# A change to a kernel

A Trainium2 kernel in raw Bass. Each change is traced through the code before it is run; then its result is given, and at the end why.

## The inputs

The reference program's inputs, by name, type and shape:

~~~text
x: float32 [625, 1024]
src: int32 [20000]
dst: int32 [20000]
edge_type_2: int32 [20000]
L0_gnn_ln_weight: float32 [1024]
L0_gnn_W_rel: float32 [2, 1024, 286]
L0_gnn_W_root: float32 [1024, 286]
L0_gnn_conv_bias: float32 [286]
L0_gnn_wo_weight: float32 [286, 1024]
L0_ffn_rW: float32 [1024, 8]
L0_ffn_rb: float32 [8]
L0_ffn_W1: float32 [8, 1024, 256]
L0_ffn_b1: float32 [8, 256]
L0_ffn_W2: float32 [8, 256, 1024]
L0_ffn_b2: float32 [8, 1024]
L0_ffn_sW1: float32 [2, 1024, 256]
L0_ffn_sb1: float32 [2, 256]
L0_ffn_sW2: float32 [2, 256, 1024]
L0_ffn_sb2: float32 [2, 1024]
~~~

## The kernel

This version passes the check below. Parts that the changes do not touch are left out, as marked.

~~~python
import concourse.bass as bass
from concourse import mybir
from contextlib import ExitStack
F32 = mybir.dt.float32
F32R = mybir.dt.float32r
F16 = mybir.dt.float16
I32 = mybir.dt.int32
U32 = mybir.dt.uint32
ALU = mybir.AluOpType
ACT = mybir.ActivationFunctionType
AX = mybir.AxisListType
class Tally:
    def __init__(self, sem):
        self.sem, self.n, self.off = sem, 0, 0
    def mark(self, ins):
        ins.then_inc(self.sem, 1)
        self.n += 1
        return self.n + self.off
    def now(self):
        return self.n + self.off
def program(nc, x, src, dst, rel, ln_w, w_rel, w_root, conv_b, wo, rw, rb, w1, b1, w2, b2, sw1, sb1, sw2, sb2, out):
    N, D = x.shape
    E = src.shape[0]
    R, _, F = w_rel.shape
    NE, _, HID = w1.shape
    NS = sw1.shape[0]
    NX = NE + NS
    P = 128
    T = -(-N // P)
    rows = [min(P, N - t * P) for t in range(T)]
    KD = D // P
    KH = HID // P
    NP = 628
    NL = NP // 2
    CE = 125
    CG = 4
# ... lines 37 to 51 stand in the diff
    DH = D // 2
    TOPK = 2
    NT = (TOPK * N + NE * (P - 1)) // P
# ... lines 55 to 58 left out
    with ctx:
        def sb(name, shape, dt=F32):
            return ctx.enter_context(nc.sbuf_tensor(name, shape, dt))
        def sem(name):
            return ctx.enter_context(nc.semaphore(name))
        xt = sb("xt", [P, 2, KD, NP], F32R)
        y_acc = sb("y_acc", [P, T, D])
        ident = sb("ident", [P, P])
        W_REL, W_ROOT, W_O = R * KD * F, KD * F, KF * D
        UNIT = KD * HID
# ... lines 69 to 97 left out
        big = sb("big", [P, max(T * R * ND, 6 * D)])
        h0 = [big[:, i * D:(i + 1) * D] for i in range(2)]
        xn = [big[:, (2 + i) * D:(3 + i) * D] for i in range(2)]
        dst_i, rel_i = (big[0:G, 5 * D + i * EG:5 * D + (i + 1) * EG].bitcast(I32) for i in range(2))
        assert 5 * D + 2 * EG <= big.shape[1]
        lnw_row = big[:, 4 * D:5 * D]
        a_t = big[:, 0:T * R * ND].rearrange("p (s r d) -> p s r d", s=T, r=R)
# ... lines 105 to 108 left out
        SLOT = KD * F
        raw = sb("raw", [P, 2 * SLOT])
        slot = [raw[:, i * SLOT:(i + 1) * SLOT] for i in range(2)]
# ... lines 112 to 115 left out
        sw2_raw = sb("sw2_raw", [P, UNIT])[:, :]
        h_in_at = D + 2 * HID + T * (P + NT)
        h_in = [tile[:, h_in_at + i * HID:h_in_at + (i + 1) * HID] for i in range(2)]
        assert h_in_at + 2 * HID <= KF * D
        xrow = nc.dram_tensor("xrow", [N, D], F32).ap()
        yrow = nc.dram_tensor("yrow", [NT * P, D], F32).ap()
        HF = F + 2
        h_at = {0: SLOT - 2 * R * HF, 1: SLOT - R * HF, 2: 0, 3: SLOT, 4: SLOT + R * HF}
# ... lines 124 to 149 stand in the diff
        rb_row = sb("rb_row", [P, NE])
        b1_rows = sb("b1_rows", [NS * KH, P])
        b1_t = sb("b1_t", [P, NS * KH])
        b1_sb = sb("b1_sb", [NE, HID])
        b1_tile = sb("b1_tile", [P, KH, NT])
        zeros = sb("zeros", [1, 512], F16)
        st = sb("st", [P, 2, 6])
        mv = sb("mv", [P, T, 2])
        rstd = sb("rstd", [P, T])
        minus_half = sb("minus_half", [P, 1])
        rstd_1 = sb("rstd_1", [P, T])
# ... lines 161 to 173 stand in the diff
        top = sb("top", [P, T, 8])
        top_i = sb("top_i", [P, T, 8], U32)
        top_f = sb("top_f", [P, T, 2])
# ... lines 177 to 187 left out
        before = sb("before", [P, P], F16)
        iota_p = sb("iota_p", [P, P], F16)
        iota_t = sb("iota_t", [P, NT])
        ones_f = sb("ones_f", [P, NT])
# ... lines 192 to 213 left out
        ps = [ctx.enter_context(nc.psum_tensor(f"ps{i}", [P, 2, 512], F32)) for i in range(4)]
# ... lines 215 to 220 left out
        s_small = sem("s_small")
# ... lines 222 to 230 left out
        s_const = sem("s_const")
        s_hi = sem("s_hi")
        s_lo = sem("s_lo")
        s_v = sem("s_v")
# ... lines 235 to 243 stand in the diff
        s_rms = sem("s_rms")
        s_h0 = sem("s_h0")
        s_xh = sem("s_xh")
        s_n = sem("s_n")
# ... lines 248 to 258 stand in the diff
        s_hs = sem("s_hs")
        s_agg = sem("s_agg")
# ... lines 261 to 269 left out
        s_rw = sem("s_rw")
# ... lines 271 to 320 left out
        def _(sp):
# ... lines 322 to 345 left out
            for part in range(3):
                sp.dma_start(b2_raw[part * B_GAP:part * B_GAP + NE, :], b2).then_inc(s_b2, 16)
                sp.dma_start(b2_raw[part * B_GAP + NE:part * B_GAP + NX, :], sb2).then_inc(s_b2, 16)
            def keep_x3(t):
                sp.wait_ge(s_x3, t + 1)
                for at, n in row_parts(rows[t]):
                    sp.dma_start(xrow[t * P + at:t * P + at + n, :], x3[t % 2][at:at + n, :]).then_inc(s_x3d[t % 2], 16)
# ... lines 353 to 372 left out
            def load_first_w2(e):
                sp.wait_ge(s_lo, U_SW1 + NS - e)
                sp.dma_start(slot[e][:, 0:UNIT].rearrange("p (k n) -> p k n", k=KH), w2v[e]).then_inc(s_sp[e], 16)
# ... lines 376 to 385 left out
            for i in range(NT):
# ... lines 387 to 391 left out
                sp.dma_start(big[:, bass.ds(ring * UNIT, UNIT)].rearrange("p (k n) -> p k n", k=KD),
                             w1v[bass.ds(e, 1)].rearrange("e p k n -> (e p) k n"), cond=new).then_inc(s_w1[i % 2], 16)
                if i >= 2:
                    sp.wait_ge(r_w2lo, i - 1)
                sp.dma_start(raw[:, bass.ds(ring * SLOT, UNIT)].rearrange("p (k n) -> p k n", k=KH),
                             w2v[bass.ds(e, 1)].rearrange("e p k n -> (e p) k n"), cond=new).then_inc(s_w2[i % 2], 16)
                if i == 7:
                    load_sw2(1)
            for t in range(T):
                sp.wait_ge(f_acc, 4 * t + 4)
# ... lines 402 to 408 stand in the diff
                     (kf2(slot[1], KD), rel_hl[0][:, 1], rel_hl[1][:, 1]),
                     (kf2(slot[0], KD), root_hl[0], root_hl[1]),
                     (wo_raw[0], wo_hl[0][0:FK, 0:2], wo_hl[1][0:FK, 0:2]),
                     (wo_raw[1], wo_hl[0][0:frows[2], 2], wo_hl[1][0:frows[2], 2])]
        def unit_lo(eng, n):
# ... lines 414 to 443 stand in the diff
            k.mark(pool.memset(xt[:, :, :, N:NP].bitcast(F32), 0.0))
            k.mark(pool.memset(gate[:, :, :], 0.0))
            k.mark(pool.memset(minus_half[:, :], -0.5))
            k.mark(pool.memset(ones_h[:, :], 1.0))
            k.mark(pool.memset(ones_f[:, :], 1.0))
            k.mark(pool.memset(before[:, :], 1.0))
            k.mark(pool.iota(iota_p[:, :], [[1, P]], base=0, channel_multiplier=0,
                             allow_small_or_imprecise_dtypes=True))
            k.mark(pool.iota(iota_t[:, :], [[1, NT]], base=0, channel_multiplier=0,
                             allow_small_or_imprecise_dtypes=True))
            k.mark(pool.iota(token[:, :], [[P, T]], base=0, channel_multiplier=1,
                             allow_small_or_imprecise_dtypes=True))
# ... lines 456 to 462 stand in the diff
            k.mark(pool.affine_select(out=ident[:, :], in_=ident[:, :], compare_op=ALU.not_equal, fill=1.0,
                                      base=0, pattern=[[-1, P]], channel_multiplier=1))
            assert k.n == N_CONST
            own = Tally(s_p)
            pool.wait_ge(s_const, N_CONST)
            def row_scale(t, n):
# ... lines 469 to 477 left out
                pool.tensor_scalar(nmr[0:r, t:t + 1], mv[0:r, t, 0:1], rstd[0:r, t:t + 1], -1.0,
                                   ALU.mult, ALU.mult).then_inc(s_ln, 1)
            row_scale(0, 0)
            for t in range(T):
# ... lines 482 to 485 left out
                own.mark(pool.tensor_scalar(rms[0:r, t:t + 1], sumsq[0:r, t:t + 1], 1.0 / D, 1e-6,
                                            ALU.mult, ALU.add))
# ... lines 488 to 493 stand in the diff
            for t in range(T):
# ... lines 495 to 501 stand in the diff
                pool.tensor_scalar(y_acc[0:r, t, :], y_acc[0:r, t, :], rstd_1[0:r, t:t + 1], nmr[0:r, t:t + 1],
                                   ALU.mult, ALU.add).then_inc(s_xh, 1)
# ... lines 504 to 517 left out
            for k in range(2 * T):
# ... lines 519 to 521 left out
                pool.indirect_dma_start(cg[k % NCG], None, yrow, bass.IndirectOffsetOnAxis(at_i[:, j, t:t + 1], 0)) \
                    .then_inc(s_cg[k % NCG], 16)
        def unit_views(e, second):
            return (kf2(sw2_raw, KH), *sw2_hl[e]) if second else (kf2(slot[1 - e][:, 0:UNIT], KD), *sw1_hl[e])
# ... lines 526 to 537 stand in the diff
            return bank[:, 0, 0:F], [[(0, bank[:, 1, 0:F + 1])],
                                     [(0, bank[:, 1, F + 1:512]), (cut, bank[:, 0, F:2 * F + 1 - cut])]]
# ... lines 540 to 544 left out
        def _(act):
            v = Tally(s_a)
            for to, frm in ((dst_i, dst), (rel_i, rel), (src_i, src)):
                act.dma_start(to, frm.rearrange("(p e) -> p e", e=EG)).then_inc(s_edge, 16)
            act.dma_start(b1_rows[:, :], sb1.rearrange("e (m p) -> (e m) p", p=P)).then_inc(s_b1, 16)
            act.dma_start(b1_sb[:, :], b1).then_inc(s_b1, 16)
            def split_rows(t, n):
                act.wait_ge(s_xr, n + 1)
                act.activation(xt[:, 0, :, t * P:t * P + rows[t]],
                               ps_rows(n)[:, :, 0:rows[t]], ACT.Copy).then_inc(s_xhi, 1)
            def unit_hi(n):
                raw_v, hi_v, _ = gnn_units[n]
                if n < 3:
                    act.wait_ge(s_raw[n % 2], 16 * (n // 2 + 1))
                else:
                    act.wait_ge(s_wo[n - 3], 16 * (1 if n == 3 else len(row_parts(frows[2]))))
                    act.wait_ge(s_h, T)
                act.activation(hi_v, raw_v, ACT.Copy).then_inc(s_hi, 1)
            def h_out(t):
                act.wait_ge(s_h, t + 1)
                act.wait_ge(s_lo, 3)
                act.activation(h_rel[t][0:rows[t], :, 0:F], ps[h_bank(t)][0:rows[t], :, 0:F], ACT.Copy).then_inc(s_hs, 1)
            for s in range(T + 1):
                if s < T:
                    t, r = s, rows[s]
                    act.wait_ge(s_ln, t + 1)
                    if t >= 2:
                        act.wait_ge(s_xr, t - 1)
                        act.wait_ge(s_n, t - 1)
                    v.mark(act.activation(h0[t % 2][0:r, :], y_acc[0:r, t, :], ACT.Identity,
                                          bias=nmr[0:r, t:t + 1], scale=rstd[0:r, t:t + 1]))
                    act.wait_ge(s_a, v.n)
                    act.activation(xn[t % 2][0:r, :], h0[t % 2][0:r, :], ACT.Square,
                                   accum_out=sumsq[0:r, t:t + 1]).then_inc(s_h0, 1)
                if s == 1:
                    unit_hi(0)
                if s >= 1:
# ... lines 582 to 629 stand in the diff
                    act.wait_ge(s_sw2, 16 * (e + 1))
                else:
                    act.wait_ge(s_raw[1 - e], 16 * (2 + (e == 1)))
                act.activation(hi_v, raw_v, ACT.Copy).then_inc(s_hi, 1)
            def rows_out(t):
                r = rows[t]
                act.wait_ge(s_ln, T + t + 1)
                if t >= 2:
                    act.wait_ge(s_xr, T + t - 1)
                    act.wait_ge(s_x3d[t % 2], 16 * (t // 2))
                act.activation(x3[t % 2][0:r, :], y_acc[0:r, t, :], ACT.Identity,
                               bias=nmr[0:r, t:t + 1], scale=rstd[0:r, t:t + 1]).then_inc(s_x3, 1)
# ... lines 642 to 668 left out
            act.activation(g_t.rearrange("p (a n) -> p a n", a=2), ps[0][0:2 * NE, :, 0:NL],
                           ACT.Copy).then_inc(s_gts, 1)
            act.wait_ge(s_gd, 1)
            act.activation(ge[:, :], gd[:, :], ACT.Exp).then_inc(s_ge, 1)
            def hidden(q):
                act.wait_ge(f_h, q + 1)
                if q < 2:
                    act.wait_ge(s_x3d[q], 16 * sum(len(row_parts(rows[t])) for t in range(q, T, 2)))
                    act.wait_ge(s_xr, 2 * T)
                else:
                    act.wait_ge(f_lo, q - 1)
                act.activation(g_sb[q % 2].rearrange("p (a n) -> p a n", a=2), hidden_bank(q)[:, :, 0:NL],
                               ACT.Gelu, bias=b1_t[:, q:q + 1]).then_inc(f_g, 1)
            def hidden_hi(q):
                act.wait_ge(f_m, q + 1)
                act.activation(ht_hl[0][:, q, :], g_sb[q % 2], ACT.Copy).then_inc(f_hi, 1)
# ... lines 685 to 690 left out
            def tile_gelu(i):
# ... lines 692 to 696 left out
                for m in range(KH):
                    ins = act.activation(h_act[i % 2][:, m, :], ps[3][:, i % 2, m * P:(m + 1) * P], ACT.Gelu,
                                         bias=b1_tile[:, m, i:i + 1])
# ... lines 700 to 706 left out
            def w2_hi(i, ring):
# ... lines 708 to 710 left out
                act.activation(w2_hl[i % 2][0], raw[:, bass.ds(ring * SLOT, UNIT)].rearrange("p (k n) -> p k n", k=KH),
                               ACT.Copy).then_inc(r_w2hi, 1)
# ... lines 713 to 728 left out
            for i in range(NT):
# ... lines 730 to 739 left out
                if i == 5:
                    act.wait_ge(s_b2, 96)
                    act.activation(b2_hl, b2_raw, ACT.Copy).then_inc(s_b2hi, 1)
        @block.vector
        def _(dve):
            v = Tally(s_v)
            def step(ins):
                v.mark(ins)
                dve.wait_ge(s_v, v.n)
            dve.wait_ge(s_const, N_CONST)
# ... lines 750 to 757 left out
            def split_rows_lo(t, n):
                dve.wait_ge(s_xhi, n + 1)
# ... lines 760 to 788 stand in the diff
                    stats(s + 1, s + 1, s_x[s + 1], 16 * len(row_parts(rows[s + 1])))
                if s in (3, 4):
                    unit_lo(dve, s - 3)
                t = s - 1
                if 0 <= t < T:
# ... lines 794 to 797 left out
                    dve.scalar_tensor_tensor(xn[t % 2][0:r, :], h0[t % 2][0:r, :], rms[0:r, t:t + 1],
                                             lnw_row[0:r, :], ALU.mult, ALU.mult).then_inc(s_n, 1)
                t = s - 2
# ... lines 801 to 830 stand in the diff
            def split_lo(e, second):
                raw_v, hi_v, lo_v = unit_views(e, second)
                dve.wait_ge(s_hi, (U_SW2 if second else U_SW1) + e + 1)
                dve.tensor_tensor(lo_v, raw_v, hi_v.bitcast(F32), ALU.subtract).then_inc(s_lo, 1)
            dve.wait_ge(s_convb, 16)
            for s in range(T + 2):
                t = s - 1
                if 0 <= t < T:
                    dve.wait_ge(s_yhi, t + 1)
                    for k in range(KF):
                        f, r = frows[k], rows[t]
                        ins = dve.tensor_tensor(yt_hl[1][0:f, k, 0:r], ps[2 + t % 2][0:f, 1, k * P:k * P + r],
# ... lines 843 to 849 left out
                if s < T:
# ... lines 851 to 868 left out
                    dve.scalar_tensor_tensor(z_sb[0:r, :], e_sb[0:r, :], -1.0, z_sb[0:r, :],
                                             ALU.add, ALU.add).then_inc(s_y, 1)
                t = s - 1
                if 0 <= t < T:
# ... lines 873 to 875 left out
                    dve.tensor_tensor(y_acc[0:r, t, :], y_acc[0:r, t, :],
                                      ps[0][0:r, :, :].rearrange("p a n -> p (a n)"), ALU.add).then_inc(s_x2, 1)
# ... lines 878 to 923 left out
            for j in range(2):
                ins = dve.tensor_tensor(hot_hi[:, j * T:(j + 1) * T, :], hot_hi[:, j * T:(j + 1) * T, :],
# ... lines 926 to 1005 left out
            for i in range(NT):
# ... lines 1007 to 1014 left out
                if i == 5:
                    dve.wait_ge(s_b2hi, 1)
                    dve.tensor_tensor(b2_hl[2 * B_GAP:KB], b2_raw[2 * B_GAP:KB, :], b2_hl[2 * B_GAP:KB].bitcast(F32),
                                      ALU.subtract).then_inc(s_b2lo, 1)
            dve.wait_ge(s_wt, 1)
            dve.tensor_copy(w_t[:, 0:N], ps[1][0:KB, :, :].rearrange("p a n -> p (a n)")[:, 0:N]).then_inc(s_wts, 1)
            def add_routed(k):
# ... lines 1022 to 1025 left out
                dve.scalar_tensor_tensor(y_acc[0:r, t, :], cg[k % NCG][0:r, :], pr[0:r, j, t:t + 1], y_acc[0:r, t, :],
                                         ALU.mult, ALU.add).then_inc(f_acc, 1)
            def add_block(b):
# ... lines 1029 to 1031 left out
                dve.tensor_tensor(y_acc[0:rows[t], t, h * DH:(h + 1) * DH], y_acc[0:rows[t], t, h * DH:(h + 1) * DH],
                                  ps[2 + b % 4 // 2][0:rows[t], b % 2, :], ALU.add).then_inc(f_acc, 1)
# ... lines 1034 to 1037 left out
        def _(pe):
            def hilo(out_ap, parts, start=True, stop=True):
                n = 3 * len(parts)
                k = 0
                for (lh, ll), (rh, rl) in parts:
                    for a, b in ((lh, rh), (lh, rl), (ll, rh)):
# ... lines 1044 to 1061 stand in the diff
                pe.wait_ge(ready, t + 1)
                if n >= 2:
                    pe.wait_ge(s_xlo, n - 1 if n < T else n)
                for k in range(KD):
                    ins = pe.transpose(ps_rows(n)[:, k, 0:rows[t]], source[t % 2][0:rows[t], k * P:(k + 1) * P],
                                       ident[0:rows[t], 0:rows[t]])
# ... lines 1068 to 1077 stand in the diff
                            [((xt[:, 0, k, cols], xt[:, 1, k, cols]), (rel_hl[0][:, r, k], rel_hl[1][:, r, k]))
# ... lines 1079 to 1090 stand in the diff
                    for r in range(R):
# ... lines 1092 to 1101 stand in the diff
                    ins = hilo(ps[h_bank(t)][0:rows[t], r, 0:F],
                               [((xt[:, 0, k, cols], xt[:, 1, k, cols]), (rel_hl[0][:, r, k], rel_hl[1][:, r, k]))],
# ... lines 1104 to 1141 stand in the diff
                cols = slice(t * P, t * P + rows[t])
                return hilo(agg_views(t)[0], [((xt[:, 0, k, cols], xt[:, 1, k, cols]), (root_hl[0][:, k], root_hl[1][:, k]))
                                       for k in range(KD)], start=whole, stop=whole)
            def aggregate(t, r, tiles, start=True, stop=True):
                cols = slice(t * P, t * P + rows[t])
# ... lines 1147 to 1169 left out
            def gates(a):
                for k in range(KD):
                    for n in range(2):
                        ins = pe.matmul(ps[0][0:2 * NE, a, 0:NL], rw_hl[:, k, :, :].rearrange("p a e -> p (a e)"),
                                        xt[:, n, k, a * NL:(a + 1) * NL],
                                        start=(k == 0 and n == 0), stop=(k == KD - 1 and n == 1))
                return ins
            def up_half(e, m, a):
                return hilo(hidden_bank(KH * e + m)[:, a, 0:NL],
                            [((sw1_hl[e][0][:, k, m * P:(m + 1) * P], sw1_hl[e][1][:, k, m * P:(m + 1) * P]),
# ... lines 1180 to 1191 stand in the diff
                if s >= 2:
                    rows_t(x3, s_x3, s - 2, T + s - 2)
                aggregate(s, 1, slot0 + slot1).then_inc(s_agg, 1)
# ... lines 1195 to 1220 left out
            pe.wait_ge(s_rw, 2)
# ... lines 1222 to 1234 left out
            for t in range(T + 1):
                o = ps[1][:, 1, t * NE:(t + 1) * NE]
                last = min(t, T - 1)
# ... lines 1238 to 1341 left out
def kernel(**inputs):
# ... lines 1343 to 1347 left out
    for name in INS:
        a = np.ascontiguousarray(inputs[name])
        arrays[f"in_{name}"] = a
        args.append(nc.dram_tensor(f"in_{name}", a.shape, mybir.dt.from_np(a.dtype), kind="ExternalInput").ap())
# ... lines 1352 to 1354 left out
~~~

## The check

Each version is built for the chip and then run in the instruction-level simulator with its race detector on. The run must end, and the outputs must be finite and agree with the reference within bounds. A version can fail by a data race, a semaphore race, a deadlock, NaN or inf, wrong values, a read of memory that it has not written, or a refusal by the build. The simulator fills memory that was never written with NaN and refuses most reads of bytes that still belong to an earlier tile. The race detector takes semaphore waits and drains, with what follows from them, as order. Queue order serves between TensorE's matmuls and transposes, except in the row-tile case below; on another engine it does not order a compute instruction's write after an earlier compute instruction's read, whatever the distance. It also counts as data races, when nothing orders them, two engines on one PSUM bank and 32-partition quadrant, reads included; two matmuls from different row tiles of one tiling mode into one bank and quadrant; and two Pool instructions in which different Q7 cores both read or both write the same 16 partitions, the cores being counted from each operand's start partition. A wait on an engine's compute instruction covers its earlier compute instructions. Most reads of SBUF or PSUM bytes last written under another tensor's name are refused, padding included.

## Change 1, to the kernel above

~~~diff
--- before.py
+++ after.py
@@ -37,15 +37,12 @@
     EG = CG * CE
     G = E // EG
     assert G * EG == E
-    H_PARTS = 4
-    assert H_PARTS <= G
-    KEYS = R * N
-    WK = 126
-    WD = WK // R
-    NW = -(-KEYS // WK)
-    ND = NW * WD
-    assert NW * WK <= 2048
-    NSRC = T * P
+    assert G <= P
+    WD = 20
+    ND = N + WD
+    NW = -(-N // WD)
+    NM = T * R * WD
+    assert NM <= 512 and NW * WD <= ND and P <= 256 and NM < 2048
     FK = 96
     KF = -(-F // FK)
     frows = [min(FK, F - k * FK) for k in range(KF)]
@@ -124,26 +121,31 @@
         assert T == len(h_at) and 3 * R * HF <= SLOT and SLOT - 2 * R * HF >= D
         h_rel = [raw[:, h_at[t]:h_at[t] + R * HF].rearrange("p (r f) -> p r f", r=R) for t in range(T)]
         work = sb("work", [P, 2 * D])
-        src_i = work[0:G, 0:EG].bitcast(I32)
-        key_f = work[0:G, EG:2 * EG]
-        src_f = work[0:G, 2 * EG:3 * EG]
-        hot_at = CG * WK // 2
-        key_hot = work[0:CE, 0:hot_at].bitcast(F16).rearrange("p (c k) -> p c k", c=CG)
-        src_hot = [work[0:CE, hot_at + c * NSRC // 2:hot_at + (c + 1) * NSRC // 2].bitcast(F16) for c in range(CG)]
-        dif_at = hot_at + CG * NSRC // 2
-        key_dif = work[0:CE, dif_at:dif_at + CG * WK // 2].bitcast(F16).rearrange("p (c k) -> p c k", c=CG)
-        assert dif_at + CG * WK // 2 <= 2 * D
+        dst_f, lo_f, hr_f = (work[0:G, i * EG:(i + 1) * EG] for i in range(3))
+        hi_i = work[0:G, 3 * EG:4 * EG].bitcast(I32)
+        src_i = sw2_raw[0:G, 0:EG].bitcast(I32)
+        N_SH, N_MH = 8, 5
+        src_hot = [sw2_raw[0:CE, i * P * CG // 2:(i + 1) * P * CG // 2].bitcast(F16)
+                   .rearrange("p (k c) -> p k c", c=CG) for i in range(N_SH)]
+        key_hot = [work[0:CE, i * NM * CG // 2:(i + 1) * NM * CG // 2].bitcast(F16)
+                   .rearrange("p (k c) -> p k c", c=CG) for i in range(N_MH)]
+        assert N_SH * P * CG // 2 <= UNIT and N_MH * NM * CG // 2 <= 2 * D
         x3 = [work[:, i * D:(i + 1) * D] for i in range(2)]
         y_out = [work[:, i * D:(i + 1) * D] for i in range(2)]
         g_sb = [work[:, i * NP:(i + 1) * NP] for i in range(2)]
         late = sb("late", [P, D])
-        iota = late[:, 0:NW * WK // 2].bitcast(F16)
+        iota_s = late[:, 0:P * CG // 2].bitcast(F16).rearrange("p (k c) -> p k c", c=CG)
+        iota_m = late[:, P * CG // 2:(P + NM) * CG // 2].bitcast(F16).rearrange("p (k c) -> p k c", c=CG)
         b2_raw = late[0:KB, :]
         mid = sb("mid", [P, 3 * F])
         z_sb, m_sb, e_sb = (mid[:, i * F:(i + 1) * F] for i in range(3))
         g_t = mid[0:2 * NE, 0:NP]
-        key_t = mid[0:CE, 0:CG * G].rearrange("p (j g) -> p j g", j=CG)
-        src_t = mid[0:CE, CG * G:2 * CG * G].rearrange("p (j g) -> p j g", j=CG)
+        EC = CG * G
+        lo_t = mid[0:CE, 0:EC // 2].bitcast(F16).rearrange("p (g c) -> p g c", c=CG)
+        v_t = mid[0:CE, EC // 2:EC].bitcast(F16).rearrange("p (g c) -> p g c", c=CG)
+        hr_t, far_t, off_t, in_t = (mid[0:CE, (1 + i) * EC:(2 + i) * EC].rearrange("p (g c) -> p g c", c=CG)
+                                    for i in range(4))
+        assert 5 * EC <= 3 * F
         bias_row = sb("bias_row", [P, F])
         rw_sb = sb("rw_sb", [P, KD, NE])
         rw_hl = sb("rw_hl", [P, KD, 2, NE], F32R)
@@ -161,13 +163,16 @@
         nmr = sb("nmr", [P, T])
         sumsq = sb("sumsq", [P, T])
         rms = sb("rms", [P, T])
-        kmm = sb("kmm", [G, 2])
-        kmm_b = sb("kmm_b", [G, 2, NW])
-        first_key = sb("first_key", [NW, 1])
-        last_key = sb("last_key", [NW, 1])
-        down, up, act_a, act_b = (late[0:NW, D - (i + 1) * G:D - i * G] for i in range(4))
-        rng = sb("rng", [NW, 4])
-        win = sb("win", [1, 2 * NW], I32)
+        ends = sb("ends", [G, 2])
+        d0_rows = sb("d0_rows", [G, P])
+        over = sb("over", [G, 1])
+        d0_b = sb("d0_b", [CE, G])
+        d0_i = sb("d0_i", [1, G], I32)
+        far_n = sb("far_n", [1, 2], I32)
+        far_f = sb("far_f", [1, 2])
+        w_base = sb("w_base", [CE, 1])
+        far_d, far_m, far_u = (sb(f"far_{n}", [CE, CG]) for n in "dmu")
+        far_v = sb("far_v", [CE, CG], F16)
         cnt = sb("cnt", [P, R])
         inv = sb("inv", [P, R])
         gate = sb("gate", [P, T, NE])
@@ -235,9 +240,8 @@
         s_a = sem("s_a")
         s_kf = sem("s_kf")
         s_kt = sem("s_kt")
-        s_rng = sem("s_rng")
-        s_rt = sem("s_rt")
-        s_win = sem("s_win")
+        s_grp = sem("s_groups")
+        s_az = sem("s_azero")
         s_ln = sem("s_ln")
         s_p = sem("s_p")
         s_mv = sem("s_mv")
@@ -248,11 +252,13 @@
         s_xr = sem("s_xr")
         s_xhi = sem("s_xhi")
         s_xlo = sem("s_xlo")
-        s_hot = [sem(f"s_hot{u}") for u in range(2)]
-        s_used = [sem(f"s_used{u}") for u in range(2)]
-        s_dif = [sem(f"s_dif{u}") for u in range(2)]
-        s_eq = [sem(f"s_eq{u}") for u in range(2)]
-        s_c = sem("s_c")
+        s_hot = sem("s_hot")
+        s_cnt = sem("s_counted")
+        s_add = sem("s_added")
+        s_fh = sem("s_farhot")
+        s_fc = sem("s_farcount")
+        s_fw = sem("s_farwindow")
+        s_far = sem("s_far")
         s_ones = sem("s_ones")
         s_at = sem("s_at")
         s_h = sem("s_h")
@@ -402,7 +408,7 @@
                 for at, n in row_parts(rows[t]):
                     sp.dma_start(out[t * P + at:t * P + at + n, :], y_acc[at:at + n, t, :]).then_inc(s_out, 16)
             sp.wait_ge(s_out, 16 * sum(len(row_parts(r)) for r in rows))
-        N_CONST = 21
+        N_CONST = 19
         def kf2(v, n):
             return v.rearrange("p (k n) -> p k n", k=n)
         gnn_units = [(kf2(slot[0], KD), rel_hl[0][:, 0], rel_hl[1][:, 0]),
@@ -414,30 +420,18 @@
             raw_v, hi_v, lo_v = gnn_units[n]
             eng.wait_ge(s_hi, n + 1)
             eng.tensor_tensor(lo_v, raw_v, hi_v.bitcast(F32), ALU.subtract).then_inc(s_lo, 1)
-        def next_regs(eng, w, window=None, needs_first=True):
-            if w + 1 == NW:
-                return None
-            first = eng.value_load(win[0:1, w + 1:w + 2], min_val=0, max_val=G - H_PARTS) if needs_first else None
-            number = eng.value_load(win[0:1, NW + w + 1:NW + w + 2], min_val=H_PARTS, max_val=G)
-            return first, number, 0 if window is None else window[2] + window[1]
-        def group_of(first, j):
-            return nc.s_assert_within(
-                first + j, 0, G - 1, skip_runtime_bounds_check_because=
-                "first + number is the end of the window's range, at most G whatever the keys are")
+        def far_loops(eng):
+            return (eng.value_load(far_n[0:1, 0:1], min_val=1, max_val=NW),
+                    eng.value_load(far_n[0:1, 1:2], min_val=1, max_val=G))
         @block.gpsimd
         def _(pool):
             k = Tally(s_const)
             k.mark(pool.memset(ident[:, :], 0.0))
-            k.mark(pool.iota(iota, [[1, NW * WK]], base=0, channel_multiplier=0,
+            k.mark(pool.iota(iota_s, [[1, P], [0, CG]], base=0, channel_multiplier=0,
                              allow_small_or_imprecise_dtypes=True))
-            k.mark(pool.iota(first_key[:, :], [[0, 1]], base=0, channel_multiplier=WK,
+            k.mark(pool.iota(iota_m, [[1, NM], [0, CG]], base=1, channel_multiplier=0,
                              allow_small_or_imprecise_dtypes=True))
-            k.mark(pool.iota(last_key[:, :], [[0, 1]], base=WK - 1, channel_multiplier=WK,
-                             allow_small_or_imprecise_dtypes=True))
-            k.mark(pool.iota(down, [[-1, G]], base=G, channel_multiplier=0,
-                             allow_small_or_imprecise_dtypes=True))
-            k.mark(pool.iota(up, [[1, G]], base=1, channel_multiplier=0,
-                             allow_small_or_imprecise_dtypes=True))
+            k.mark(pool.memset(w_base[:, :], -float(WD)))
             k.mark(pool.iota(e_idx[:, :], [[1, NE]], base=0, channel_multiplier=0,
                              allow_small_or_imprecise_dtypes=True))
             k.mark(pool.memset(zeros[:, :], 0.0))
@@ -456,7 +450,7 @@
             k.mark(pool.iota(e_row[:, :], [[0, 1]], base=0, channel_multiplier=1,
                              allow_small_or_imprecise_dtypes=True))
             k.mark(pool.memset(w_sb[:, :, :], 0.0))
-            pool.wait_ge(s_const, 14)
+            pool.wait_ge(s_const, 12)
             k.mark(pool.affine_select(out=before[:, :], in_=before[:, :], compare_op=ALU.is_ge, fill=0.0,
                                       base=-1, pattern=[[1, P]], channel_multiplier=-1))
             pool.wait_ge(s_const, 1)
@@ -488,6 +482,16 @@
                 pool.wait_ge(s_p, own.n)
                 pool.tensor_tensor(rms[0:r, t:t + 1], rms[0:r, t:t + 1], minus_half[0:r, :],
                                    ALU.pow).then_inc(s_rms, 1)
+            last = (T - 1) % 2
+            pool.wait_ge(s_kt, 1)
+            pool.memset(big[:, 5 * D:], 0.0).then_inc(s_az, 1)
+            pool.wait_ge(s_n, T - 1)
+            pool.memset(h0[1 - last], 0.0).then_inc(s_az, 1)
+            pool.wait_ge(s_xr, T - 1)
+            pool.memset(xn[1 - last], 0.0).then_inc(s_az, 1)
+            pool.wait_ge(s_xr, T)
+            for v in (h0[last], xn[last], lnw_row):
+                pool.memset(v, 0.0).then_inc(s_az, 1)
             pool.wait_ge(s_lo, 2)
             unit_lo(pool, 2)
             pool.wait_ge(s_lo, 3)
@@ -495,7 +499,7 @@
                 pool.memset(h_rel[t][:, :, F:HF], 1.0).then_inc(s_ones, 1)
             for n in range(3, NG):
                 unit_lo(pool, n)
-            pool.wait_ge(s_c, NW)
+            pool.wait_ge(s_at, 1)
             pool.memset(late[:, :], 0.0).then_inc(s_z, 1)
             for t in range(T):
                 r = rows[t]
@@ -526,12 +530,10 @@
         def h_bank(t):
             return 3 - t % 2
         h_steps = [(t, r, k) for t in range(2, T) for r in range(R) for k in range(KD)]
-        h_slots = H_PARTS * (NW - 2)
-        def steps_of(slot):
-            return h_steps[len(h_steps) * slot // h_slots:len(h_steps) * (slot + 1) // h_slots]
-        def tiles_done(w):
-            return [t for part in range(H_PARTS) for t, r, k in steps_of(H_PARTS * (w - 1) + part)
-                    if (r, k) == (R - 1, KD - 1)] if 1 <= w <= NW - 2 else []
+        def steps_of(g):
+            return h_steps[len(h_steps) * g // G:len(h_steps) * (g + 1) // G]
+        def count_bank(n):
+            return ps[n % 4 // 2][:, n % 2, 0:NM]
         def agg_views(t):
             bank = ps[2 + t % 2][0:rows[t]]
             cut = 512 - (F + 1)
@@ -582,48 +584,15 @@
                     split_rows(s - 1, s - 1)
                 if s in (1, 4):
                     unit_hi(1 + s // 4)
-                if s == T - 1:
-                    act.wait_ge(s_win, 1)
-                    window_next = next_regs(act, -1)
                 if s == 2:
                     act.wait_ge(s_bt, 1)
                     act.activation(b1_t[:, :], ps[2][:, 1, 0:NS * KH], ACT.Copy).then_inc(s_b1t, 1)
-            act.wait_ge(s_n, T)
-            def window_difs(w, window):
-                first, number, before = window
-                with act.Fori(0, number) as j:
-                    group = group_of(first, j)
-                    for h in range(2):
-                        act.wait_ge(s_eq[h], before + j + 1)
-                        for c in (2 * h, 2 * h + 1):
-                            ins = act.activation(key_dif[:, c, :], iota[0:CE, w * WK:(w + 1) * WK], ACT.Identity,
-                                                 bias=key_t[:, c, bass.ds(group, 1)], scale=-1.0)
-                        ins.then_inc(s_dif[h], 1)
-            def window_out(w):
-                u = w % 2
-                act.wait_ge(s_c, w + 1)
-                act.activation(a_t[:, 0:T - 1, :, w * WD:(w + 1) * WD],
-                               ps[u][:, 0, 0:(T - 1) * WK].rearrange("p (s d r) -> p s r d", s=T - 1, r=R),
-                               ACT.Copy)
-                act.activation(a_t[:, T - 1, :, w * WD:(w + 1) * WD],
-                               ps[u][:, 1, 0:WK].rearrange("p (d r) -> p r d", r=R), ACT.Copy).then_inc(s_at, 1)
-                for t in tiles_done(w):
-                    h_out(t)
-            for w in range(NW):
-                window, window_next = window_next, next_regs(act, w, window_next)
-                window_difs(w, window)
-                if w == 0:
-                    h_out(0)
-                    h_out(1)
-                else:
-                    window_out(w - 1)
-                if w == NW - 1:
-                    unit_hi(3)
-                    unit_hi(4)
-                if w == NW - 2:
-                    act.wait_ge(s_small, 32)
-                    act.activation(rw_hl[:, :, 0, :], rw_sb[:, :, :], ACT.Copy).then_inc(s_rw, 1)
-            window_out(NW - 1)
+            for t in range(T):
+                h_out(t)
+            act.wait_ge(s_small, 32)
+            act.activation(rw_hl[:, :, 0, :], rw_sb[:, :, :], ACT.Copy).then_inc(s_rw, 1)
+            unit_hi(3)
+            unit_hi(4)
             def split_hi(e, second):
                 raw_v, hi_v, _ = unit_views(e, second)
                 if second:
@@ -760,29 +729,36 @@
                 cols = slice(t * P, t * P + rows[t])
                 dve.tensor_tensor(xt[:, 1, :, cols], ps_rows(n)[:, :, 0:rows[t]],
                                   xt[:, 0, :, cols].bitcast(F32), ALU.subtract).then_inc(s_xlo, 1)
-            def ranges():
+            def groups():
                 dve.wait_ge(s_kt, 1)
-                dve.tensor_copy(key_t, ps[2][0:CE, 0, 0:CG * G].rearrange("p (j g) -> p j g", j=CG))
-                step(dve.tensor_copy(src_t, ps[2][0:CE, 0, CG * G:2 * CG * G].rearrange("p (j g) -> p j g", j=CG)))
-                kmin, kmax = ps[3][0:NW, 0, 0:G], ps[3][0:NW, 0, G:2 * G]
-                step(dve.tensor_scalar(act_a, kmax, first_key[:, :], None, ALU.is_ge))
-                step(dve.scalar_tensor_tensor(act_a, kmin, last_key[:, :], act_a, ALU.is_le, ALU.mult))
-                step(dve.tensor_tensor(act_b, act_a, down, ALU.mult))
-                step(dve.tensor_tensor(act_a, act_a, up, ALU.mult))
-                step(dve.tensor_reduce(rng[:, 0:1], act_b, AX.X, ALU.max))
-                step(dve.tensor_reduce(rng[:, 1:2], act_a, AX.X, ALU.max))
-                step(dve.tensor_scalar(rng[:, 2:3], rng[:, 0:1], -1.0, float(G), ALU.mult, ALU.add))
-                step(dve.tensor_scalar(rng[:, 2:3], rng[:, 2:3], float(G - H_PARTS), None, ALU.min))
-                step(dve.tensor_tensor(rng[:, 3:4], rng[:, 1:2], rng[:, 2:3], ALU.subtract))
-                dve.tensor_scalar(rng[:, 3:4], rng[:, 3:4], float(H_PARTS), None, ALU.max).then_inc(s_rng, 1)
+                parts = [ps[2][0:CE, 0, n * EC:(n + 1) * EC].rearrange("p (c g) -> p g c", c=CG) for n in range(3)]
+                dst_p, lo_p, hr_p = parts
+                d0_v = d0_b[:, :].rearrange("p (g a) -> p g a", a=1).to_broadcast([CE, G, CG])
+                v.mark(dve.tensor_copy(d0_b[:, :], ps[3][0:CE, 0, 0:G]))
+                v.mark(dve.tensor_copy(hr_t, hr_p))
+                step(dve.tensor_scalar(far_f[:, :], ps[3][0:1, 0, G:G + 2], 1.0, None, ALU.min))
+                v.mark(dve.tensor_scalar(far_n[:, 0:1], far_f[:, 0:1], float(NW - 1), 1.0, ALU.mult, ALU.add))
+                v.mark(dve.tensor_scalar(far_n[:, 1:2], far_f[:, 1:2], float(G - 1), 1.0, ALU.mult, ALU.add))
+                v.mark(dve.tensor_copy(d0_i[:, :], d0_b[0:1, :]))
+                v.mark(dve.tensor_copy(lo_t, lo_p))
+                step(dve.tensor_tensor(off_t, dst_p, d0_v, ALU.subtract))
+                v.mark(dve.tensor_scalar(in_t, off_t, float(WD), None, ALU.is_ge))
+                step(dve.scalar_tensor_tensor(hr_t, hr_t, float(WD), off_t, ALU.mult, ALU.add))
+                step(dve.scalar_tensor_tensor(far_t, dst_p, 1e3, in_t, ALU.add, ALU.mult))
+                v.mark(dve.tensor_scalar(far_t, far_t, -1e3, None, ALU.add))
+                step(dve.tensor_scalar(in_t, off_t, float(WD), None, ALU.is_lt))
+                step(dve.scalar_tensor_tensor(v_t, hr_t, 1.0, in_t, ALU.add, ALU.mult))
+                dve.tensor_tensor(hr_t, hr_t, off_t, ALU.subtract).then_inc(s_grp, 1)
             stats(0, 0, s_x[0], 16)
             dve.wait_ge(s_edge, 48)
-            step(dve.scalar_tensor_tensor(key_f, dst_i, float(R), rel_i, ALU.mult, ALU.add))
-            step(dve.tensor_copy(src_f, src_i))
-            step(dve.tensor_reduce(kmm[:, 0:1], key_f, AX.X, ALU.min))
-            step(dve.tensor_reduce(kmm[:, 1:2], key_f, AX.X, ALU.max))
-            dve.tensor_copy(kmm_b[:, :, :], kmm[:, :].rearrange("p (a b) -> p a b", b=1)
-                            .to_broadcast([G, 2, NW])).then_inc(s_kf, 1)
+            v.mark(dve.tensor_copy(dst_f, dst_i))
+            step(dve.tensor_scalar(hi_i, src_i, 7, None, ALU.arith_shift_right))
+            v.mark(dve.scalar_tensor_tensor(lo_f, hi_i, -float(P), src_i, ALU.mult, ALU.add))
+            v.mark(dve.scalar_tensor_tensor(hr_f, hi_i, float(R), rel_i, ALU.mult, ALU.add))
+            v.mark(dve.tensor_reduce(ends[:, 0:1], dst_f, AX.X, ALU.min))
+            step(dve.tensor_reduce(ends[:, 1:2], dst_f, AX.X, ALU.max))
+            v.mark(dve.scalar_tensor_tensor(over[:, :], ends[:, 0:1], float(WD), ends[:, 1:2], ALU.add, ALU.is_le))
+            dve.tensor_copy(d0_rows[:, :], ends[:, 0:1].to_broadcast([G, P])).then_inc(s_kf, 1)
             stats(1, 1, s_x[1], 16)
             for s in range(1, T + 2):
                 if s + 1 < T:
@@ -801,30 +777,56 @@
                 if 0 <= t < T:
                     split_rows_lo(t, t)
                 if s == 1:
-                    ranges()
-                if s == T - 1:
-                    dve.wait_ge(s_win, 1)
-                    window_next = next_regs(dve, -1)
-                if s == 2:
-                    dve.wait_ge(s_rt, 1)
-                    dve.tensor_copy(win[:, :], ps[3][0:1, 1, 0:2 * NW]).then_inc(s_win, 1)
-            def window_hots(window):
-                first, number, before = window
-                with dve.Fori(0, number) as j:
-                    group = group_of(first, j)
-                    for h in range(2):
-                        dve.wait_ge(s_used[h], before + j + 1)
-                        cs = slice(2 * h, 2 * h + 2)
-                        dve.wait_ge(s_dif[h], before + j + 1)
-                        dve.tensor_scalar(key_hot[:, cs, :], key_dif[:, cs, :], 0.0, None,
-                                          ALU.is_equal).then_inc(s_eq[h], 1)
-                        for c in (2 * h, 2 * h + 1):
-                            ins = dve.tensor_scalar(src_hot[c], iota[0:CE, 0:NSRC],
-                                                    src_t[:, c, bass.ds(group, 1)], None, ALU.is_equal)
-                        ins.then_inc(s_hot[h], 1)
-            for w in range(NW):
-                window, window_next = window_next, next_regs(dve, w, window_next)
-                window_hots(window)
+                    groups()
+            def hots(n, lo, key):
+                dve.tensor_tensor(src_hot[n % N_SH], iota_s[0:CE],
+                                  lo.rearrange("p (a c) -> p a c", a=1).to_broadcast([CE, P, CG]), ALU.is_equal)
+                return dve.tensor_tensor(key_hot[n % N_MH], iota_m[0:CE],
+                                         key.rearrange("p (a c) -> p a c", a=1).to_broadcast([CE, NM, CG]), ALU.is_equal)
+            def add_counts(n, at):
+                part = a_t[:, :, :, bass.ds(at, WD)]
+                return dve.tensor_tensor(part, part, count_bank(n).rearrange("p (s r d) -> p s r d", s=T, r=R), ALU.add)
+            def first_dst(g):
+                return dve.value_load(d0_i[0:1, g:g + 1], min_val=0, max_val=N - 1)
+            def add_group(g, at):
+                dve.wait_ge(s_cnt, g + 1)
+                if g == 0:
+                    dve.wait_ge(s_az, 6)
+                else:
+                    dve.wait_ge(s_add, g)
+                add_counts(g, at).then_inc(s_add, 1)
+            LAG = 2
+            dve.wait_ge(s_grp, 1)
+            starts = []
+            for g in range(G + LAG):
+                if g < G:
+                    hots(g, lo_t[:, g, :], v_t[:, g, :]).then_inc(s_hot, 1)
+                    starts.append(first_dst(g))
+                if g >= LAG:
+                    add_group(g - LAG, starts[g - LAG])
+            windows, members = far_loops(dve)
+            dve.wait_ge(s_add, G)
+            FAR_OPS = 6
+            with dve.Fori(0, windows) as w:
+                dve.tensor_scalar(w_base[:, :], w_base[:, :], float(WD), None, ALU.add).then_inc(s_fw, 1)
+                with dve.Fori(0, members) as g:
+                    dve.wait_ge(s_fw, w + 1)
+                    done = (w * G + g) * FAR_OPS
+                    far, hr = (t[:, bass.ds(g, 1), :].rearrange("p a c -> p (a c)") for t in (far_t, hr_t))
+                    dve.tensor_scalar(far_d[:, :], far, w_base[:, :], None, ALU.subtract).then_inc(s_far, 1)
+                    dve.wait_ge(s_far, done + 1)
+                    dve.tensor_scalar(far_m[:, :], far_d[:, :], 0.0, None, ALU.is_ge).then_inc(s_far, 1)
+                    dve.scalar_tensor_tensor(far_u[:, :], far_d[:, :], 1.0, hr, ALU.add, ALU.add).then_inc(s_far, 1)
+                    dve.wait_ge(s_far, done + 3)
+                    dve.scalar_tensor_tensor(far_m[:, :], far_d[:, :], float(WD), far_m[:, :],
+                                             ALU.is_lt, ALU.mult).then_inc(s_far, 1)
+                    dve.wait_ge(s_far, done + 4)
+                    dve.tensor_tensor(far_v[:, :], far_u[:, :], far_m[:, :], ALU.mult).then_inc(s_far, 1)
+                    dve.wait_ge(s_far, done + 5)
+                    hots(G, lo_t[:, bass.ds(g, 1), :].rearrange("p a c -> p (a c)"), far_v[:, :]).then_inc(s_fh, 1)
+                    dve.wait_ge(s_fc, w * G + g + 1)
+                    add_counts(G, w * WD).then_inc(s_far, 1)
+            dve.memset(far_u[:, :], 0.0).then_inc(s_at, 1)
             dve.wait_ge(s_rw, 1)
             dve.tensor_tensor(rw_hl[:, :, 1, :], rw_sb[:, :, :], rw_hl[:, :, 0, :].bitcast(F32),
                               ALU.subtract).then_inc(s_rw, 1)
@@ -1044,18 +1046,14 @@
                         ins = pe.matmul(out_ap, a, b, start=start and k == 0, stop=stop and k == n - 1)
                         k += 1
                 return ins
-            for used in (*s_used, *s_eq):
-                pe.sem_inc(used, 1)
             pe.wait_ge(s_const, N_CONST)
             pe.wait_ge(s_kf, 1)
-            for n, v in enumerate((key_f, src_f)):
+            for n, v in enumerate((dst_f, lo_f, hr_f)):
                 for j in range(CG):
                     c = (CG * n + j) * G
                     pe.transpose(ps[2][0:CE, 0, c:c + G], v[:, j * CE:(j + 1) * CE], ident[0:G, 0:G])
-            for n in range(2):
-                ins = pe.matmul(ps[3][0:NW, 0, n * G:(n + 1) * G], kmm_b[:, n, :], ident[0:G, 0:G],
-                                start=True, stop=True)
-            ins.then_inc(s_kt, 1)
+            pe.matmul(ps[3][:, 0, 0:G], d0_rows[:, :], ident[0:G, 0:G], start=True, stop=True)
+            pe.matmul(ps[3][0:1, 0, G:G + 2], over[:, :], ones_f[0:G, 0:2], start=True, stop=True).then_inc(s_kt, 1)
             pe.wait_ge(s_b1, 32)
             pe.transpose(ps[2][:, 1, 0:NS * KH], b1_rows[:, :], ident[0:NS * KH, 0:NS * KH]).then_inc(s_bt, 1)
             def rows_t(source, ready, t, n):
@@ -1068,10 +1066,6 @@
                 ins.then_inc(s_xr, 1)
             for t in range(2):
                 rows_t(xn, s_n, t, t)
-            pe.wait_ge(s_rng, 1)
-            pe.matmul(ps[3][0:1, 1, 0:NW], rng[:, 2:3], ident[0:NW, 0:NW], start=True, stop=True)
-            pe.matmul(ps[3][0:1, 1, NW:2 * NW], rng[:, 3:4], ident[0:NW, 0:NW],
-                      start=True, stop=True).then_inc(s_rt, 1)
             def project(t, r):
                 cols = slice(t * P, t * P + rows[t])
                 return hilo(ps[h_bank(t)][0:rows[t], r, 0:F],
@@ -1079,12 +1073,10 @@
                              for k in range(KD)])
             for t in range(2, T):
                 rows_t(xn, s_n, t, t)
-                if t == T - 1:
-                    window_next = next_regs(pe, -1, None, False)
                 if t >= 3:
                     pe.wait_ge(s_xlo, t - 2)
                     if t == 3:
-                        pe.wait_ge(s_win, 1)
+                        pe.wait_ge(s_grp, 1)
                         pe.wait_ge(s_lo, R)
                     else:
                         pe.wait_ge(s_b1t, 1)
@@ -1092,10 +1084,8 @@
                         ins = project(t - 3, r)
                     ins.then_inc(s_h, 1)
             pe.wait_ge(s_xlo, T)
-            def h_part(w, part):
-                if not 1 <= w <= NW - 2:
-                    return
-                for t, r, k in steps_of(H_PARTS * (w - 1) + part):
+            def project_steps(g):
+                for t, r, k in steps_of(g):
                     if r == 0 and k == 0:
                         pe.wait_ge(s_hs, t - 1)
                     cols = slice(t * P, t * P + rows[t])
@@ -1104,38 +1094,23 @@
                                start=k == 0, stop=k == KD - 1)
                     if r == R - 1 and k == KD - 1:
                         ins.then_inc(s_h, 1)
-            def window_counts(w, window):
-                first, number, before = window
-                u = w % 2
-                if w >= 2:
-                    pe.wait_ge(s_at, w - 1)
-                full, last = ps[u][:, 0, 0:(T - 1) * WK], ps[u][:, 1, 0:WK]
-                for o in (full, last):
-                    pe.matmul(o, zeros[:, 0:P], zeros[:, 0:o.shape[1]], start=True, stop=False)
-                def group(j):
-                    for h in range(2):
-                        pe.wait_ge(s_hot[h], before + j + 1)
-                        for c in (2 * h, 2 * h + 1):
-                            for s in range(T):
-                                o = full[:, s * WK:(s + 1) * WK] if s < T - 1 else last
-                                ins = pe.matmul(o, src_hot[c][:, s * P:(s + 1) * P], key_hot[:, c, :],
-                                                start=False, stop=False)
-                        ins.then_inc(s_used[h], 1)
-                at = 0
-                for part in range(H_PARTS):
-                    end = number * (part + 1) // H_PARTS if part + 1 < H_PARTS else number
-                    with pe.Fori(at, end) as j:
-                        group(j)
-                    if part + 1 < H_PARTS:
-                        h_part(w, part)
-                    at = end
-                for o in (full, last):
-                    ins = pe.matmul(o, zeros[:, 0:P], zeros[:, 0:o.shape[1]], start=False, stop=True)
-                ins.then_inc(s_c, 1)
-            for w in range(NW):
-                window, window_next = window_next, next_regs(pe, w, window_next, False)
-                window_counts(w, window)
-                h_part(w, H_PARTS - 1)
+            def count(n):
+                for c in range(CG):
+                    ins = pe.matmul(count_bank(n), src_hot[n % N_SH][:, :, c], key_hot[n % N_MH][:, :, c],
+                                    start=c == 0, stop=c == CG - 1)
+                return ins
+            for g in range(G):
+                pe.wait_ge(s_hot, g + 1)
+                if g >= 4:
+                    pe.wait_ge(s_add, g - 3)
+                count(g).then_inc(s_cnt, 1)
+                project_steps(g)
+            def count_far():
+                windows, members = far_loops(pe)
+                with pe.Fori(0, windows) as w:
+                    with pe.Fori(0, members) as g:
+                        pe.wait_ge(s_fh, w * G + g + 1)
+                        count(G).then_inc(s_fc, 1)
             def root(t, whole=True):
                 if t >= 2:
                     pe.wait_ge(s_ylo, t - 1)
@@ -1180,12 +1155,16 @@
                               (xt[:, 0, k, a * NL:(a + 1) * NL], xt[:, 1, k, a * NL:(a + 1) * NL]))
                              for k in range(KD)])
             pe.wait_ge(s_lo, 3)
-            pe.wait_ge(s_at, NW)
-            pe.wait_ge(s_hs, T)
-            pe.wait_ge(s_ones, T)
             slot0, slot1 = (0, 1, 2), (3, 4)
             for s in range(T - 1):
+                if s == 0:
+                    pe.wait_ge(s_hs, T - 1)
                 root(s)
+                if s == 0:
+                    count_far()
+                    pe.wait_ge(s_at, 1)
+                    pe.wait_ge(s_hs, T)
+                    pe.wait_ge(s_ones, T)
                 aggregate(s, 0, slot0 + slot1)
                 if s >= 1:
                     elu_t(s - 1)
~~~

### Trace

**Step 1. Hunks in order.**
- Shapes: the key windows go; `WD = 20`, `ND = N + WD`, `NW`, `NM = T * R * WD`.
- Views: `work`, `late`, `mid` and `sw2_raw` get new ones; `src_i` and the eight `src_hot` slots go to `sw2_raw`, the five `key_hot` slots to `work`.
- Small tensors: `kmm`, `rng`, `win` and others go; `ends`, `d0_rows`, `over`, `d0_b`, `d0_i`, `far_*`, `w_base` come.
- Semaphores: old window set out; `s_grp`, `s_az`, `s_cnt`, `s_add`, `s_fh`, `s_fc`, `s_fw`, `s_far` in; `s_hot` becomes one.
- `N_CONST` 21 to 19, one Pool wait 14 to 12; Pool zeroes `big`.
- ACT loses the window work; DVE gets `groups`, `hots`, adds and a far loop; PE gets `count`, `count_far` and moved waits.

**Step 2. Constants.** Five iotas are replaced by `iota_s`, `iota_m`, `w_base`: 21 - 5 + 3 = 19, and 14 - 2 = 12. Both agree.

**Step 3. Sizes.** `ps[0]` holds D as two 512 banks, so D = 1024. `gnn_units` has two relation units, so R = 2. NP = 628, and with `h_at` of five entries T = 5. Then NM = 200, under 512. `key_hot` takes 5*400 = 2000 of 2048 words. The iotas take 256 + 400 words of `late`. `big` grows from about 6300 to about 6450 words, some 600 bytes; the total cannot be formed and growth is small. Values up to 200 are exact in fp16.

**Step 4. Edge preparation on DVE.** `dst_f` is marked and the `hi_i` step waits for both. `lo_f` and `hr_f` read `hi_i` after that. `ends` minimum is marked, maximum stepped, so `over` and `d0_rows` read finished values. `s_kf` rises on `d0_rows`; a wait on it covers `over`, `lo_f`, `hr_f` too. PE waits `s_kf` before its transposes, which is the line that closes it.

**Step 5. PE setup.** Transposes land at `c = (CG * n + j) * G` in `ps[2]` bank 0, matching `"p (c g) -> p g c"`. `d0_rows.T @ ident` gives d0[g] on every partition. `over` with `ones_f[0:G, 0:2]` gives the far count in two columns. All operands start at partition 0, so no second row tile arises. `ones_f` is covered by `N_CONST`.

**Step 6. `groups()`.** Is any read too early? `far_f` is stepped before `far_n`. `off_t` is stepped before `in_t` and `hr_t`. `far_t` first step reads `in_t` after the `hr_t` step. `in_t` is rewritten after the `far_t` step finished reading it. `v_t` is stepped before `hr_t` loses `off_t`. Each instruction has at most one PSUM tensor input. PSUM reuse: `project(0)` writes `ps[3]` at t = 3 after `pe.wait_ge(s_grp, 1)`; `project(1)` comes later on PE. No gap here.

**Step 7. Zeroing `a_t`.** The tail of `big` held `dst_i` and `rel_i`; `s_kt` follows `s_kf`, after their reads. last = 0. `h0[1]` is last read for t = 3, and s_n >= 4 closes it. `xn[1]` needs s_xr >= 4, `h0[0]`, `xn[0]` and `lnw_row` need s_xr >= 5. Six memsets cover all of `big`, and `dve.wait_ge(s_az, 6)` precedes the first add.

**Step 8. Hot ring.** g = 0: DVE writes slots 0 and 0 after `s_grp`; `work`'s old contents were read by PE before `s_kt`. g = 2: hots(2), then add 0 waits s_cnt 1. g = 5: `key_hot` slot 0 is rewritten; the last add was group 2, which waited s_cnt >= 3, so count 0 is finished. g = 8: `src_hot` slot 0 likewise. The end: adds G-2 and G-1 follow without hots. The first unsignalled `src_hot` write is covered by the `s_hot` increment behind it.

**Step 9. Count banks.** count(g) uses bank g % 4 over `ps[0]`, `ps[1]`. At g = 4, s_add >= 1 frees bank 0; before that `pe.wait_ge(s_xlo, T)` frees the row-transpose banks. Projections use `ps[2]` and `ps[3]`, so the open accumulation groups keep apart. Adds are chained by `dve.wait_ge(s_add, g)`. The add's index reaches N - 1 + 20, inside ND.

**Step 10. Values.** `v_t` is 20*hr + off + 1 inside the window and 0 outside; `iota_m` begins at 1, so 0 matches nothing. The order (s, r, d) equals hi, relation, offset. Edges outside have `far_t` = dst, the rest -1000. Every edge is counted once.

**Step 11. Far loop.** With no far edge the counts are 1 and 1; otherwise NW and G, so `w * G + g` has no holes. Six increments per pass match `FAR_OPS`. Pass two waits done + 1 = 7, which covers the add at 6, so PSUM, `a_t`, `far_m`, `far_u` and `far_v` are reused in order; `far_d` is rewritten before that wait, its readers having been waited for in pass one. `w_base` is rewritten after the waited `far_d`. The first hots follows `s_add` G; later ones follow `s_fc`. The last window ends at 640, inside ND. `far_u`'s closing memset follows the waited `far_v`, and `s_at` covers all before it.

**Step 12. Cycles.** PE reaches `count_far` after `root(0)`, which needs s_lo 3 and s_hs 4. `ps[2]` was last read by `h_out(3)`, which s_hs >= 4 covers; `ps[3]` needs s_hs 5, waited before the later roots. ACT's `h_out` needs s_h from `project_steps` and s_lo 3 from Pool, and Pool's new waits depend only on transposes. t = 4 needs s_hs 3 from `h_out(2)`, which needs only s_h 3. Pool waits `s_at` only after its `unit_lo` calls. No cycle is visible.

**Step 13. `sw2_raw`.** Could `load_sw2(0)` land during the counts? Its body and first call are left out, and so are any other waits on `s_at`. The printed `load_first_w2` waits for late `s_lo` units, but nothing printed settles `load_sw2`. That remains open.

**Step 14. Other overlays.** `late` is zeroed after `s_at`; `mid` is rewritten by DVE after its far reads, which `s_fc` and `s_far` waits cover. `x3` in `work` is written after statistics that follow aggregation. These hold.

**Step 15. Weighing.** No fault is found in printed lines. The riskiest access is the `src_hot` ring in `sw2_raw`; its reuse is closed by `dve.wait_ge(s_cnt, g + 1)`, while the unseen DMA guard is the main doubt, with a race as the alternative. The forecast is a pass.

Verdict before the run: it passes the check (chance of passing: 73 in 100).

### Result

The version passed the check. It also gave the right result on a Trainium2 chip.

## Why change 1 passed

A near version failed with a data race:

~~~text
RaceCondition: Single-core race (core 0)
WRITE(mid) without proper synchronization with prior op READ(mid) which is DVE instruction #29, but this WRITE is only synchronized with DVE instructions through #28.
Prior Instruction I-1971 : DVE TensorScalarPtr wait:S[s_v]>=23 out=[dt.float32@mid_set+320:[[858, 125], [1, 160]]] in=[dt.float32@ps2_set:[[1024, 125], [1, 40], [40, 4]], 1000, dt.float32@mid_set+640:[[858, 125], [1, 160]]] op0=AluOpType.add reverse0=False op1=AluOpType.mult reverse1=False apply_transpose=False is_tensor_scalar_addr=False is_scalar_tensor_tensor=True is_tensor_tensor_scan=False negate_second_output=False  update:S[s_v]++1
[cut]
~~~

From that version to this one:

~~~diff
--- before.py
+++ after.py
@@ -745,7 +745,7 @@
                 v.mark(dve.tensor_scalar(in_t, off_t, float(WD), None, ALU.is_ge))
                 step(dve.scalar_tensor_tensor(hr_t, hr_t, float(WD), off_t, ALU.mult, ALU.add))
-                v.mark(dve.scalar_tensor_tensor(far_t, dst_p, 1e3, in_t, ALU.add, ALU.mult))
+                step(dve.scalar_tensor_tensor(far_t, dst_p, 1e3, in_t, ALU.add, ALU.mult))
+                v.mark(dve.tensor_scalar(far_t, far_t, -1e3, None, ALU.add))
                 step(dve.tensor_scalar(in_t, off_t, float(WD), None, ALU.is_lt))
-                v.mark(dve.tensor_scalar(far_t, far_t, -1e3, None, ALU.add))
                 step(dve.scalar_tensor_tensor(v_t, hr_t, 1.0, in_t, ALU.add, ALU.mult))
                 dve.tensor_tensor(hr_t, hr_t, off_t, ALU.subtract).then_inc(s_grp, 1)
~~~

The easiest place to break is the scratch reuse inside `groups()`. `in_t` first holds the is_ge mask, is read by the first `far_t` instruction, and is then overwritten by the is_lt mask. All three run on DVE. The rule, given with the check, is that queue order off TensorE does not order a compute instruction's write after an earlier compute instruction's read. The line that keeps it right is `step(dve.scalar_tensor_tensor(far_t, dst_p, 1e3, in_t, ALU.add, ALU.mult))`, because `step` waits on `s_v` before the next instruction.

The near version had `v.mark` there, and the is_lt write came directly after it. Its message fits. With EC = 160 (the access patterns show 40 by 4), `far_t` starts at 320, `off_t` at 480 and `in_t` at 640 in `mid`. The prior instruction I-1971 writes `mid_set+320`, reads `mid_set+640` and takes `dst_p` from `ps2_set`, so it is that `far_t` line. The message says the later WRITE to `mid` is synchronized only through #28 while the read is #29. That write is cut off, but the printed lines identify it: `in_t` is the only view of `mid` that I-1971 reads, and the next instruction of the near version, the is_lt line, writes it with no wait between.

The same `step` also orders the -1000 shift, which reads and rewrites `far_t`.

The trace in hindsight. The forecast was right. Step 6 decided it: "`in_t` is rewritten after the `far_t` step finished reading it", exactly the order the near version lacked.

Step 12 has two false phrases. "Pool's new waits depend only on transposes": `pool.wait_ge(s_n, T - 1)` waits on DVE's `scalar_tensor_tensor` into `xn`, and `s_kt` is raised by a matmul. "`h_out(2)`, which needs only s_h 3": `h_out` also has `act.wait_ge(s_lo, 3)`, which Pool's first `unit_lo` call, `unit_lo(pool, 2)`, completes after DVE's two. Neither closes a cycle.

Steps 13 and 14 rested partly on left-out lines: the `load_sw2` guard and the order before `x3`. The pass settles both for the checker; the correct chip result is consistent with it but proves no order.

To carry over. When a DVE sequence reuses a scratch view for a second mask, check that the last reader of the first mask is waited on, not merely marked, before the overwriting instruction.
